# Padding of the expert row regions in DRAM: from a full fill before the scatters to a runtime fill behind each expert's last row

A Trainium2 kernel in raw Bass, reviewed for correctness before it was run.

## The reference

~~~python
import numpy as np
import jax
import jax.numpy as jnp
def _softmax(x, axis=-1):
    return jax.nn.softmax(x, axis=axis)
def _gelu(x):
    return jax.nn.gelu(x, approximate=True)
def _silu(x):
    return jax.nn.silu(x)
def _sigmoid(x):
    return jax.nn.sigmoid(x)
def _layernorm(x, axis=-1, eps=1e-05):
    m = jnp.mean(x, axis=axis, keepdims=True)
    v = jnp.var(x, axis=axis, keepdims=True)
    return (x - m) / jnp.sqrt(v + eps)
def _scatter_add(tgt, idx, src, axis=0):
    return tgt.at[idx].add(src)
def _segment_sum(src, seg, n):
    return jax.ops.segment_sum(src, seg, n)
kernel_name = 'mk_seq_postln_d1_jaxref_r8_c03fac'
def setup_inputs(seed: int=0):
    np.random.seed(seed)
    _w = jnp.asarray
    def _L0_attn_setup():
        import jax, jax.numpy as jnp
        import numpy as np
        HEADS = 4
        EPS = 1e-05
        GATE_LOGIT_NORMALIZER = 16.0
        B, N, D = (4, 256, 128)
        DK, DV, R = (128, 256, 16)
        def _gla_scan(q, k, v, gk):
            dk, dv = (q.shape[1], v.shape[1])
            def step(S, inp):
                q_t, k_t, v_t, g_t = inp
                S = S * jnp.exp(g_t)[:, None] + k_t[:, None] * v_t[None, :]
                return (S, q_t @ S)
            S0 = jnp.zeros((dk, dv), q.dtype)
            _, o = jax.lax.scan(step, S0, (q, k, v, gk))
            return o
        key = jax.random.key(seed)
        ks = jax.random.split(key, 10)
        s = 0.02
        return {'x': jax.random.normal(ks[0], (B, N, D), jnp.float32), 'Wq': jax.random.normal(ks[1], (D, DK), jnp.float32) * s, 'Wk': jax.random.normal(ks[2], (D, DK), jnp.float32) * s, 'Wv': jax.random.normal(ks[3], (D, DV), jnp.float32) * s, 'Wg': jax.random.normal(ks[4], (D, DV), jnp.float32) * s, 'Wgk1': jax.random.normal(ks[5], (D, R), jnp.float32) * s, 'Wgk2': jax.random.normal(ks[6], (R, DK), jnp.float32) * s, 'bgk2': jnp.zeros((DK,), jnp.float32), 'Wo': jax.random.normal(ks[7], (DV, D), jnp.float32) * s, 'g_norm_weight': jnp.ones((DV // HEADS,), jnp.float32)}
    _L0_attn_in = _L0_attn_setup()
    def _L0_ffn_setup():
        import jax, jax.numpy as jnp
        import numpy as np
        K = 2
        key = jax.random.key(seed)
        ks = jax.random.split(key, 7)
        B, S, D, E = (2, 256, 128, 8)
        H = 4 * D
        sd = 1.0 / np.sqrt(D)
        sh = 1.0 / np.sqrt(H)
        return {'x': jax.random.normal(ks[0], (B, S, D), jnp.float32), 'Wr': jax.random.normal(ks[1], (D, E), jnp.float32) * sd, 'br': jax.random.normal(ks[2], (E,), jnp.float32) * sd, 'W1': jax.random.normal(ks[3], (E, D, H), jnp.float32) * sd, 'b1': jax.random.normal(ks[4], (E, H), jnp.float32) * sd, 'W2': jax.random.normal(ks[5], (E, H, D), jnp.float32) * sh, 'b2': jax.random.normal(ks[6], (E, D), jnp.float32) * sh}
    _L0_ffn_in = _L0_ffn_setup()
    _d = {'L0_attn_x': _L0_attn_in['x'], 'L0_attn_Wq': _L0_attn_in['Wq'], 'L0_attn_Wk': _L0_attn_in['Wk'], 'L0_attn_Wv': _L0_attn_in['Wv'], 'L0_attn_Wg': _L0_attn_in['Wg'], 'L0_attn_Wgk1': _L0_attn_in['Wgk1'], 'L0_attn_Wgk2': _L0_attn_in['Wgk2'], 'L0_attn_bgk2': _L0_attn_in['bgk2'], 'L0_attn_Wo': _L0_attn_in['Wo'], 'L0_attn_g_norm_weight': _L0_attn_in['g_norm_weight'], 'L0_ffn_Wr': _L0_ffn_in['Wr'], 'L0_ffn_br': _L0_ffn_in['br'], 'L0_ffn_W1': _L0_ffn_in['W1'], 'L0_ffn_b1': _L0_ffn_in['b1'], 'L0_ffn_W2': _L0_ffn_in['W2'], 'L0_ffn_b2': _L0_ffn_in['b2']}
    _x0 = _d['L0_attn_x']
    _d['L0_attn_x'] = jax.random.normal(jax.random.fold_in(jax.random.key(seed), 1), (1, 2048, 128), dtype=_x0.dtype)
    del _x0
    return _d
def reference(L0_attn_x, L0_attn_Wq, L0_attn_Wk, L0_attn_Wv, L0_attn_Wg, L0_attn_Wgk1, L0_attn_Wgk2, L0_attn_bgk2, L0_attn_Wo, L0_attn_g_norm_weight, L0_ffn_Wr, L0_ffn_br, L0_ffn_W1, L0_ffn_b1, L0_ffn_W2, L0_ffn_b2):
    def _L0_attn_ref(x, Wq, Wk, Wv, Wg, Wgk1, Wgk2, bgk2, Wo, g_norm_weight):
        import jax, jax.numpy as jnp
        import numpy as np
        HEADS = 4
        EPS = 1e-05
        GATE_LOGIT_NORMALIZER = 16.0
        B, N, D = (4, 256, 128)
        DK, DV, R = (128, 256, 16)
        def _gla_scan(q, k, v, gk):
            dk, dv = (q.shape[1], v.shape[1])
            def step(S, inp):
                q_t, k_t, v_t, g_t = inp
                S = S * jnp.exp(g_t)[:, None] + k_t[:, None] * v_t[None, :]
                return (S, q_t @ S)
            S0 = jnp.zeros((dk, dv), q.dtype)
            _, o = jax.lax.scan(step, S0, (q, k, v, gk))
            return o
        b, n, d = x.shape
        h = HEADS
        dk = Wq.shape[1] // h
        dv = Wv.shape[1] // h
        split = lambda t, hd: t.reshape(b, n, h, hd).transpose(0, 2, 1, 3)
        q = split(x @ Wq, dk) * dk ** (-0.5)
        k = split(x @ Wk, dk)
        v = split(x @ Wv, dv)
        gk = jax.nn.log_sigmoid(x @ Wgk1 @ Wgk2 + bgk2) / GATE_LOGIT_NORMALIZER
        gk = split(gk, dk)
        o = jax.vmap(jax.vmap(_gla_scan))(q, k, v, gk)
        o = o.transpose(0, 2, 1, 3)
        g = (x @ Wg).reshape(b, n, h, dv)
        o = o * jax.lax.rsqrt(jnp.mean(o * o, axis=-1, keepdims=True) + EPS) * g_norm_weight
        o = o * (g * jax.nn.sigmoid(g))
        return o.reshape(b, n, h * dv) @ Wo
    def _L0_ffn_ref(x, Wr, br, W1, b1, W2, b2):
        import jax, jax.numpy as jnp
        import numpy as np
        K = 2
        E = Wr.shape[-1]
        scores = jnp.einsum('bsd,de->bse', x, Wr) + br
        _, topk_idx = jax.lax.top_k(scores, K)
        indicator = jax.nn.one_hot(topk_idx, E, dtype=scores.dtype).sum(-2)
        neg_inf = jnp.asarray(-jnp.inf, scores.dtype)
        weights = jax.nn.softmax(jnp.where(indicator > 0, scores, neg_inf), axis=-1)
        out = jnp.zeros_like(x)
        for i in range(E):
            xi = x * indicator[..., i:i + 1]
            h = jax.nn.relu(jnp.einsum('bsd,dh->bsh', xi, W1[i]) + b1[i])
            yi = jnp.einsum('bsh,hd->bsd', h, W2[i]) + b2[i]
            out = out + yi * weights[..., i:i + 1]
        return out
    x = L0_attn_x
    x = _layernorm(x + _L0_attn_ref(x, L0_attn_Wq, L0_attn_Wk, L0_attn_Wv, L0_attn_Wg, L0_attn_Wgk1, L0_attn_Wgk2, L0_attn_bgk2, L0_attn_Wo, L0_attn_g_norm_weight), axis=-1)
    x = _layernorm(x + _L0_ffn_ref(x, L0_ffn_Wr, L0_ffn_br, L0_ffn_W1, L0_ffn_b1, L0_ffn_W2, L0_ffn_b2), axis=-1)
    return x
_drawn_inputs = setup_inputs
def setup_inputs(seed=0):
    import zlib
    import numpy as np
    out = dict(_drawn_inputs(seed))
    spreads = {'L0_attn_bgk2': (0.0, 2.0), 'L0_attn_g_norm_weight': (1.0, 0.556)}
    factors = {'L0_attn_Wgk1': 27.575, 'L0_attn_Wgk2': 23.258}
    for name, (base, spread) in spreads.items():
        noise = np.random.default_rng([zlib.crc32(name.encode()), seed]).standard_normal(out[name].shape)
        drawn = base * np.exp(spread * noise) if base else spread * noise
        out[name] = jnp.asarray(drawn.astype(out[name].dtype))
    for name, factor in factors.items():
        out[name] = (out[name] * factor).astype(out[name].dtype)
    return out
~~~

## The kernel before

This version passed the check below.

Parts that the change does not touch are left out, as marked.

~~~python
from contextlib import ExitStack
import concourse.bass as bass
from concourse import mybir
F32 = mybir.dt.float32
BF16 = mybir.dt.bfloat16
I32 = mybir.dt.int32
U32 = mybir.dt.uint32
ACT = mybir.ActivationFunctionType
ALU = mybir.AluOpType
AX_X = mybir.AxisListType.X
P = 128
HEADS = 4
EPS = 1e-5
GATE_NORMALIZER = 16.0
GROUP = 512
SAFE = 64.0
TOP = 2
FT = 2
AHEAD = 10
IDLE_PRODUCTS = 3
HELD = 13
W1S = 3
LOWER = 3
EARLY_TILES = 10
def build(nc, x, Wq, Wk, Wv, Wg, Wgk1, Wgk2, bgk2, Wo, g_norm, Wr, br, W1, b1, W2, b2, out):
    _, N, D = x.shape
    R = Wgk1.shape[1]
    DV = Wv.shape[1]
    E = Wr.shape[1]
    H = W1.shape[2]
    dk = P // HEADS
    dv = DV // HEADS
    T = N // P
    NG = N // GROUP
    TG = GROUP // P
    MID = P // 2 - 1
    HC = H // P
    DVC = DV // P
    NB = T // 2
    CAP = N + P
    ROW = D + 2
    SLOTS = (TOP * N - E) // P + E
    EARLY = (TOP * P * EARLY_TILES - E * (P - 1) + P - 1) // P
    EARLY_BATCHES = EARLY_TILES // 2
# ... lines 45 to 47 left out
    rows = nc.dram_tensor("expert_rows", [E * CAP, ROW], F32, kind="Internal").ap()
    results = nc.dram_tensor("expert_results", [TOP * N, D], F32, kind="Internal").ap()
    results_tok = results.rearrange("(p j k) d -> p j (k d)", p=P, k=TOP)
    with ExitStack() as ctx:
        def sb(name, shape, dt=F32):
            return ctx.enter_context(nc.sbuf_tensor(name, shape, dt))
        def sem(name):
            return ctx.enter_context(nc.semaphore(name))
# ... lines 56 to 64 left out
        gnorm_sb = sb("gnorm_sb", [P, 1])
        wr_sb = sb("wr_sb", [P, E])
        br_sb = sb("br_sb", [P, E])
        b1_in = sb("b1_in", [E * HC, P])
        b1_sb = sb("b1_sb", [P, E * HC])
        w2_sb = sb("w2_sb", [P, E, HC * D])
        b2_sb = sb("b2_sb", [P, E, D])
        ident = sb("ident", [P, P])
        causal = sb("causal", [P, P])
        keep = sb("keep", [P, P], I32)
        before = sb("before", [P, P])
        before_count = sb("before_count", [P, P], BF16)
        ones_count = sb("ones_count", [P, P], BF16)
        head_pick = sb("head_pick", [P, HEADS])
        block_ones = sb("block_ones", [P, P])
        seg = sb("seg", [P, GROUP])
        eps_sb = sb("eps_sb", [P, 1])
        expert_id = sb("expert_id", [P, E])
        expert_row = sb("expert_row", [P, E])
        slot_id = sb("slot_id", [P, SLOTS])
        pad_row = sb("pad_row", [P, ROW])
        xT = sb("xT", [P, N])
        wgk1T = sb("wgk1T", [R, P])
        wgk = sb("wgk", [P, P])
        wo_sb = sb("wo_sb", [P, DVC, D + E])
        centre = sb("centre", [P, P])
        wrc = sb("wrc", [P, E])
        early = sb("cum_and_q", [P, 2, N])
        cum, qT = early[:, 0, :], early[:, 1, :]
        w1_sb = early[:, :, :].rearrange("p a n -> p (a n)")
        assert E * H == 2 * N
        kT = sb("kT", [P, N])
        gT = sb("gT", [P, N])
        dist = sb("dist", [P, 2, GROUP])
        eq = sb("eq", [P, 2, GROUP])
        ek = sb("ek", [P, 2, GROUP])
        rest = sb("rest", [P, T])
        hop = sb("hop", [P, T])
        carry = sb("carry", [P, T])
        qm = sb("qm", [P, N])
        km = sb("km", [P, N])
        soft, zb = qm, km
        qc = sb("qc", [P, N])
# ... lines 108 to 121 left out
        rstd = sb("rstd", [P, 2, 1])
        xr = sb("xr", [P, T, TOP, ROW])
        score = sb("score", [P, T, E])
        top8 = sb("top8", [P, T, 8])
# ... lines 126 to 145 left out
        pair_slot = sb("pair_slot", [P, 1])
        in_slot = sb("in_slot", [P, SLOTS])
        table = sb("table", [1, 2, SLOTS], I32)
        xg = sb("xg", [P, HELD, ROW])
        w1_buf = [km[:, n * H:(n + 1) * H] for n in range(W1S)]
        xgT, yb = (kT[:, 3 * D * n:3 * D * (n + 1)].rearrange("p (u d) -> p u d", d=D) for n in range(2))
# ... lines 152 to 164 left out
        worst = sb("worst", [1, 1])
        wide_flag = sb("wide_flag", [1, 1], I32)
        decay, outer, states, q_states = qm, km, qc, qc
        v_col = xr[:, :, 0, 0:D].rearrange("p t (h k) -> p t h k", k=dk)
        v_heads = v_sb[:, :, :].rearrange("p t (h v) -> p t h v", v=dv)
        psum = ctx.enter_context(nc.psum_tensor("psum", [P, 8, 512], F32))
# ... lines 171 to 180 left out
        s_seed = sem("constants_zeroed")
        s_const = sem("constants_made")
        s_dinit = sem("vector_buffers_set")
        s_job = sem("projection_in_psum")
# ... lines 185 to 222 left out
        s_rstd = sem("rstd_done")
        s_x1 = sem("x1_done")
        s_centre = sem("centring_matrix_made")
        s_woT_bank = sem("output_weights_transposed")
        s_woT = sem("output_weights_transposed_copied")
        s_wrc = sem("centred_router_copied")
        s_wol = sem("output_to_logit_weights_done")
        s_score = sem("score_kept")
        s_top = sem("top8_found")
        s_topat = sem("top_indices_found")
        s_hot = sem("one_hot_done")
        s_sofar = sem("running_hits_done")
        s_egap = sem("exp_gap_done")
        s_log_sum = sem("log_weight_sum_done")
        s_w1st = sem("first_weight_done")
        s_weight = sem("weights_done")
        s_place0 = sem("places_taken")
        s_placed = sem("places_picked")
        s_slot = sem("slots_done")
        s_xcopy = sem("second_rows_copied")
        s_pad = sem("rows_padded")
        s_scat_early = sem("early_rows_scattered")
        s_scat_late = sem("late_rows_scattered")
        s_pair = sem("pair_constant")
        s_early_count = sem("early_counts_in_psum")
        s_early_pos = sem("early_positions_in_psum")
        s_early_entries = sem("early_entries_in_psum")
        s_early_step = sem("early_table_step")
        s_early_table = sem("early_table_done")
        s_late_pos = sem("late_positions_in_psum")
        s_late_entries = sem("late_entries_in_psum")
        s_late_step = sem("late_table_step")
        s_late_table = sem("late_table_done")
        s_xg = [sem(f"rows_gathered{u}") for u in range(HELD)]
        s_w1 = sem("w1_loaded")
        s_w1_slot = sem("w1_copied_for_slot")
        s_gt = sem("rows_transposed")
        s_gT = sem("rows_transposed_copied")
        s_ha = sem("hidden_lower_in_psum")
        s_hb = sem("hidden_upper_in_psum")
        s_hTa = sem("hidden_lower_done")
        s_hTb = sem("hidden_upper_done")
        s_ye = sem("expert_out_in_psum")
# ... lines 266 to 297 left out
        def wide(ap, n):
            return ap.unsqueeze(2).to_broadcast([ap.shape[0], ap.shape[1], n])
        V_STEPS = 5 + 2 * NG
        V_END = 1 + dv * V_STEPS
        AGE_O, AGE_GATE, AGE_OUT, AGE_ROW, AGE_PLACE = 1, 2, 3, 4, 4
        ROUNDS = T + AGE_PLACE
# ... lines 304 to 312 left out
            t = i - lag
            return t // 2 if 0 <= t < T and t % 2 else None
        EARLY_ROUND = T
        FIRST_ROWS = ROUNDS - 2
        assert EARLY_ROUND >= 2 * EARLY_BATCHES + AGE_PLACE
        def out_bank(i):
            return bank[4 + 2 * (i % 2)]
        def hot_of(b):
            return pile[:, b, 1:1 + 2 * TOP, :].rearrange("p (t k) e -> p t k e", k=TOP)
        def expert_of(engine, i):
            return engine.value_load(table[0:1, 0, i:i + 1], min_val=0, max_val=E - 1)
        block = ctx.enter_context(nc.Block())
        @block.sync
        def _(sp):
            for g in range(NG):
                sp.dma_start(x_sb[:, g * TG:(g + 1) * TG, 0:D], x_tok[:, g * TG:(g + 1) * TG, :]).then_inc(s_x[g], 16)
            sp.dma_start(wv_sb[:, :], Wv).then_inc(s_vgw, 16)
            sp.dma_start(wg_sb[:, :], Wg).then_inc(s_vgw, 16)
            sp.dma_start(wo_in[:, :, :], Wo.rearrange("(c p) d -> p c d", p=P)).then_inc(s_wo, 16)
            for c in range(P // dv):
                sp.dma_start(gnorm_sb[c * dv:(c + 1) * dv, :], g_norm.rearrange("(p a) -> p a", a=1)).then_inc(s_wo, 16)
            sp.wait_ge(s_const, 4)
            for e in range(E):
                sp.dma_start(rows[e * CAP:(e + 1) * CAP, :].rearrange("(n p) c -> p n c", p=P),
                             pad_row[:, :].unsqueeze(1).to_broadcast([P, CAP // P, ROW])).then_inc(s_pad, 16)
            sp.dma_start(w2_sb[:, :, :].rearrange("p e (j d) -> p e j d", d=D),
                         W2.rearrange("e (j p) d -> p e j d", p=P)).then_inc(s_w2, 16)
            sp.dma_start(b2_sb[:, :, :], b2.partition_broadcast(P)).then_inc(s_w2, 16)
            sp.wait_ge(s_qm, NG)
            for x in range(E):
                sp.dma_start(w1_sb[:, x * H:(x + 1) * H], W1[x, :, :]).then_inc(s_w1, 16)
            def gather(i):
                u = i % HELD
                if i == 0:
                    sp.wait_ge(s_early_table, 2)
                elif i == EARLY:
                    sp.wait_ge(s_late_table, 2)
                r = sp.value_load(table[0:1, 1, i:i + 1], min_val=0, max_val=E * CAP - P)
                if i == 0:
                    sp.wait_ge(s_scat_early, 16 * TOP * EARLY_TILES)
                elif i == EARLY:
                    sp.wait_ge(s_scat_late, 16 * TOP * (T - EARLY_TILES))
                if i >= HELD:
                    sp.wait_ge(s_out[(i - HELD) % AHEAD], ((i - HELD) // AHEAD + 1) * 16)
                sp.dma_start(xg[:, u, :], rows[bass.ds(r, P), :]).then_inc(s_xg[u], 16)
            for i in range(SLOTS):
                gather(i)
            for u in range(AHEAD):
                sp.wait_ge(s_out[u], 16 * len(range(u, SLOTS, AHEAD)))
            for g in range(T // FT):
                sp.dma_start(ysum[:, g * FT:(g + 1) * FT, :], results_tok[:, g * FT:(g + 1) * FT, :]).then_inc(s_ysum[g], 16)
            for g in range(T // FT):
                sp.wait_ge(s_result_even, g + 1)
                sp.wait_ge(s_result_odd, g + 1)
                sp.dma_start(out_rows[:, g * FT:(g + 1) * FT, :], result[:, g * FT:(g + 1) * FT, :]).then_inc(s_stored, 16)
            sp.wait_ge(s_stored, 16 * (T // FT))
        @block.gpsimd
        def _(pool):
            pool.memset(ident[:, :], 0.0).then_inc(s_seed, 1)
            pool.memset(causal[:, :], 1.0).then_inc(s_seed, 1)
            pool.memset(before[:, :], 1.0).then_inc(s_seed, 1)
            pool.memset(head_pick[:, :], 0.0).then_inc(s_seed, 1)
            pool.memset(block_ones[:, :], 0.0).then_inc(s_seed, 1)
            pool.memset(pad_row[:, :], 0.0).then_inc(s_seed, 1)
            n = [0]
            def const(ins):
                n[0] += 1
                ins.then_inc(s_const, 1)
                pool.wait_ge(s_const, n[0])
            pool.wait_ge(s_seed, 6)
            const(pool.affine_select(out=ident[:, :], in_=ident[:, :], compare_op=ALU.not_equal, fill=1.0,
# ... lines 384 to 388 left out
            def count_up(ap, pattern, base, channel):
                const(pool.iota(ap, pattern=pattern, base=base, channel_multiplier=channel,
                                allow_small_or_imprecise_dtypes=True))
            count_up(pad_row[:, ROW - 1:ROW].bitcast(U32), [[1, 1]], TOP * N, 1)
            for h in range(HEADS):
                const(pool.memset(head_pick[h * dk:(h + 1) * dk, h:h + 1], 1.0))
            for c in range(P // dv):
                const(pool.memset(block_ones[c * dv:(c + 1) * dv, c * dv:(c + 1) * dv], 1.0))
            count_up(expert_id[:, :], [[1, E]], 0, 0)
            count_up(expert_row[:, :], [[CAP, E]], 0, 0)
            count_up(pair_id[:, :], [[1, 1]], 0, 1)
            count_up(slot_id[:, :], [[1, SLOTS]], 0, 0)
            count_up(xr[:, :, :, ROW - 1].bitcast(U32), [[TOP * P, T], [1, TOP]], 0, TOP)
            pool.wait_ge(s_job, at["xT", NG - 1] + 1)
            pool.tensor_scalar(x_sb[:, :, 0:D], x_sb[:, :, 0:D], 0.5, None, ALU.mult).then_inc(s_xhalf, 1)
# ... lines 404 to 415 left out
                if t >= 2:
                    pool.wait_ge(s_og, t - 1)
                pool.tensor_tensor(rgate[:, t % 2, :, :], rrms[:, t % 2, :, :], gate[:, :, t * P:(t + 1) * P],
                                   ALU.mult).then_inc(s_rg, 1)
            def scatter_rows(t):
                for k in range(TOP):
                    pool.indirect_dma_start(out=rows[:, :], in_=xr[:, t, k, :], in_offset=None,
                                            out_offset=bass.IndirectOffsetOnAxis(ap=slot[:, t, k:k + 1], axis=0)
                                            ).then_inc(s_scat_early if t < EARLY_TILES else s_scat_late, 16)
            pool.wait_ge(s_jact, n_act)
            for i in range(ROUNDS + 2):
                t = at_age(i, AGE_GATE)
                if t is not None:
                    gate_over_rms(t)
                if TG <= i + 2 < T:
                    scale_k(i + 2)
                b = batch_at(i, AGE_PLACE + 1)
                if b is not None:
                    pool.wait_ge(s_slot, b + 1)
                    pool.wait_ge(s_weight, b + 1)
                    pool.wait_ge(s_xcopy, 2 * (b + 1))
                    if b == 0:
                        pool.wait_ge(s_pad, 16 * E)
                    scatter_rows(2 * b)
                b = batch_at(i, AGE_PLACE + 2)
                if b is not None:
                    scatter_rows(2 * b + 1)
            def scatter_results(i):
                u, r = i % AHEAD, i % HELD
                pool.wait_ge(s_xg[r], (i // HELD + 1) * 16)
                if i >= AHEAD:
                    pool.wait_ge(s_out[u], (i // AHEAD) * 16)
                pool.wait_ge(s_yw, i + 1)
                pool.indirect_dma_start(out=results[:, :], in_=yw[:, u, :], in_offset=None,
                                        bounds_check=TOP * N - 1, oob_is_err=False,
                                        out_offset=bass.IndirectOffsetOnAxis(ap=xg[:, r, ROW - 1:ROW].bitcast(U32), axis=0)
                                        ).then_inc(s_out[u], 16)
            for i in range(SLOTS):
                scatter_results(i)
            for g in range(T // FT):
                t = slice(g * FT, (g + 1) * FT)
                pool.wait_ge(s_ysum[g], 16)
                pool.tensor_tensor(acc[:, t, :], ysum[:, t, 0:D], ysum[:, t, D:2 * D], ALU.add).then_inc(s_acc, 1)
        @block.scalar
        def _(act):
# ... lines 461 to 504 left out
            act.wait_ge(s_flag, 1)
            too_wide = act.value_load(wide_flag[0:1, 0:1], min_val=0, max_val=1)
            with act.If(too_wide):
                act.wait_ge(s_qm, 1)
# ... lines 509 to 558 left out
            def hidden_lower(i):
                h = i % 3
                if i == 0:
                    act.wait_ge(s_early_table, 2)
                elif i == EARLY:
                    act.wait_ge(s_late_table, 2)
                e = expert_of(act, i)
# ... lines 566 to 568 left out
                for n in range(LOWER):
                    act.activation(hT[:, h, n, :], bank[2 * (i % 2)][:, n * P:(n + 1) * P], ACT.Relu,
                                   bias=b1_sb[:, bass.ds(e * HC + n, 1)]).then_inc(s_hTa, 1)
            def act_step(i):
                hidden_lower(i)
                if i + 2 < SLOTS:
                    copy_rows(i + 2)
            for i in range(ROUNDS):
# ... lines 577 to 591 left out
                if i == FIRST_ROWS:
                    copy_rows(0)
                    copy_rows(1)
            for i in range(SLOTS):
                act_step(i)
            def normalize_odd(g):
# ... lines 598 to 611 left out
        def _(dve):
# ... lines 613 to 620 left out
            dve.memset(seg[:, 0::P], 0.0).then_inc(s_dinit, 1)
            dve.wait_ge(s_const, 3)
            dve.tensor_copy(before_count[:, :], before[:, :]).then_inc(s_dinit, 1)
            dve.tensor_copy(keep[:, :], causal[:, :]).then_inc(s_dinit, 1)
# ... lines 625 to 627 left out
            def take_z(g):
# ... lines 629 to 631 left out
                dve.tensor_scalar(zb[:, g * GROUP:(g + 1) * GROUP], bank_of("z", g), bgk2_sb[:, 0:1], None,
                                  ALU.add).then_inc(s_jdve, 1)
            take_xT(0)
            dve.wait_ge(s_job, at["wgk1T", 0] + 1)
# ... lines 636 to 646 left out
            def log_decays(g):
# ... lines 648 to 654 left out
                if g == 0:
                    dve.wait_ge(s_dinit, 10)
                dve.tensor_tensor_scan(cum[:, c], seg[:, :], gT[:, c], 0.0, ALU.mult, ALU.add).then_inc(s_cum, 1)
                dve.wait_ge(s_cum, g + 1)
                dve.tensor_tensor(rest[:, t], cg[:, :, P - 1], cg[:, :, MID], ALU.subtract).then_inc(s_rest, 1)
# ... lines 660 to 681 left out
            dve.wait_ge(s_rest, NG)
            dve.tensor_tensor(hop[:, 1:T], rest[:, 0:T - 1], tiles(cum[:, :])[:, 1:T, MID], ALU.add).then_inc(s_hop, 1)
            scale_q(0)
            dve.wait_ge(s_span, 2 * NG)
# ... lines 686 to 693 left out
            dve.tensor_scalar(wo_sb[:, :, 0:D], wo_in[:, :, :], gnorm_sb[:, 0:1], 0.5, ALU.mult, ALU.mult).then_inc(s_wo2, 1)
            dve.tensor_scalar(centre[:, :], ident[:, :], -1.0 / D, None, ALU.add).then_inc(s_centre, 1)
            pair_step = [0]
            def pair_const(ins):
                pair_step[0] += 1
                ins.then_inc(s_pair, 1)
                dve.wait_ge(s_pair, pair_step[0])
            dve.wait_ge(s_const, 15)
            pair_const(dve.tensor_reduce(pair_pick[:, :], ident[:, :].rearrange("p (n e) -> p e n", e=E), AX_X, ALU.add))
            pair_const(dve.tensor_tensor(pair_pick_id[:, :], pair_pick[:, :], expert_id[:, :], ALU.mult))
            pair_const(dve.tensor_reduce(pair_value[:, 0:1], pair_pick_id[:, :], AX_X, ALU.add))
            pair_const(dve.tensor_tensor(pair_n[:, :], pair_id[:, :], pair_value[:, 0:1], ALU.subtract))
            pair_const(dve.tensor_scalar(pair_first[:, :], pair_n[:, :], float(P // E), None, ALU.mult))
            pair_const(dve.tensor_scalar(pair_next[:, :], pair_first[:, :], float(P), None, ALU.add))
            pair_const(dve.tensor_scalar(pair_value[:, 1:2], pair_value[:, 0:1], float(CAP), float(P - CAP), ALU.mult, ALU.add))
            pair_const(dve.tensor_tensor(pair_value[:, 1:2], pair_value[:, 1:2], pair_first[:, :], ALU.add))
            dve.wait_ge(s_flag, 1)
            too_wide = dve.value_load(wide_flag[0:1, 0:1], min_val=0, max_val=1)
            with dve.If(too_wide):
                with dve.Fori(0, dv) as v:
                    turn = v * V_STEPS + 1
                    dve.wait_ge(s_turn, turn)
                    dve.tensor_scalar(v_col, v_heads[:, :, :, bass.ds(v, 1)].to_broadcast([P, T, HEADS, dk]),
                                      1.0, None, ALU.mult).then_inc(s_turn, 1)
                    for g in range(NG):
# ... lines 719 to 721 left out
                    dve.wait_ge(s_turn, turn + 2 + NG)
                    dve.tensor_tensor_scan(states[:, :], decay[:, :], outer[:, :], 0.0, ALU.mult, ALU.add).then_inc(s_turn, 1)
                    for g in range(NG):
                        c = slice(g * GROUP, (g + 1) * GROUP)
                        dve.wait_ge(s_turn, turn + 3 + NG + g)
                        dve.tensor_tensor(q_states[:, c], qT[:, c], states[:, c], ALU.mult).then_inc(s_turn, 1)
                    dve.wait_ge(s_turn, turn + 4 + 2 * NG)
                    dve.tensor_scalar(v_heads[:, :, :, bass.ds(v, 1)].rearrange("p t h a -> p t (h a)"),
                                      bank[4][:, 0:T * HEADS].rearrange("p (t h) -> p t h", h=HEADS),
                                      1.0, None, ALU.mult).then_inc(s_turn, 1)
# ... lines 732 to 740 left out
            def mask_scores(t):
                dve.wait_ge(s_a, t + 1)
                if t >= 2:
                    dve.wait_ge(s_o, t - 1)
                dve.copy_predicated(aT[:, t % 2, :, :], keep[:, :].unsqueeze(1).to_broadcast([P, HEADS, P]),
                                    psum[:, 0:HEADS, 0:P]).then_inc(s_aT, 1)
            def residual(t):
                if t == 0:
                    dve.wait_ge(s_xhalf, 1)
                dve.tensor_tensor(res[:, t % 2, :], bank[7][:, 256:256 + D + E], x_sb[:, t, :], ALU.add).then_inc(s_res, 1)
            def update_state(t):
                if t >= 2:
# ... lines 753 to 755 left out
                else:
                    dve.wait_ge(s_state, t)
                    dve.scalar_tensor_tensor(state[:, t % 2, :], state[:, (t - 1) % 2, :], carry[:, t:t + 1],
                                             bank[7][:, 0:DV], ALU.mult, ALU.add).then_inc(s_state, 1)
            def take_score(t):
                b = t % 2
                dve.wait_ge(s_rstd, t + 1)
                dve.scalar_tensor_tensor(score[:, t, :], res[:, b, D:D + E], rstd[:, b, :], br_sb[:, :], ALU.mult,
                                         ALU.add).then_inc(s_score, 1)
            def take_stats(t):
                dve.wait_ge(s_res, t + 1)
# ... lines 767 to 795 left out
            def one_hot(b):
                tt = slice(2 * b, 2 * b + 2)
                dve.wait_ge(s_topat, 2 * b + 2)
                dve.tensor_tensor(hot_of(b), expert_id[:, :].unsqueeze(1).unsqueeze(1).to_broadcast([P, 2, TOP, E]),
                                  top_at[:, tt, 0:TOP].unsqueeze(3).to_broadcast([P, 2, TOP, E]), ALU.is_equal).then_inc(s_hot, 1)
            def count_hits(b):
                dve.wait_ge(s_hot, b + 1)
                if b:
                    dve.wait_ge(s_sofar, b)
                with nc.allow_low_precision(reason="counts up to the number of tiles are exact"):
                    dve.tensor_reduce(pile[:, b + 1, 0, :], pile[:, b, :, :].rearrange("p r e -> p e r"), AX_X, ALU.add).then_inc(s_sofar, 1)
            def weigh(b):
                tt = slice(2 * b, 2 * b + 2)
                dve.wait_ge(s_w1st, b + 1)
                dve.tensor_tensor(xr[:, tt, 1, D], egap[:, tt], xr[:, tt, 0, D], ALU.mult).then_inc(s_weight, 1)
            def take_places(b):
                tt = slice(2 * b, 2 * b + 2)
                dve.tensor_tensor(place[:, tt, :], bank[7][:, 400:400 + 2 * E].rearrange("p (t e) -> p t e", e=E),
                                  expert_row[:, :].unsqueeze(1).to_broadcast([P, 2, E]), ALU.add).then_inc(s_place0, 1)
            def pick_places(b):
                tt = slice(2 * b, 2 * b + 2)
                dve.wait_ge(s_place0, b + 1)
                dve.tensor_tensor(placed[:, tt, :, :], hot_of(b), place[:, tt, :].unsqueeze(2).to_broadcast([P, 2, TOP, E]),
                                  ALU.mult).then_inc(s_placed, 1)
            def sum_places(b):
                tt = slice(2 * b, 2 * b + 2)
                dve.wait_ge(s_placed, b + 1)
                with nc.allow_low_precision(reason="one whole number and zeros"):
                    dve.tensor_reduce(slot[:, tt, :], placed[:, tt, :, :], AX_X, ALU.add).then_inc(s_slot, 1)
            early_step, late_step = [0], [0]
            def early_chain(ins):
                early_step[0] += 1
                ins.then_inc(s_early_step, 1)
                dve.wait_ge(s_early_step, early_step[0])
            def late_chain(ins):
                late_step[0] += 1
                ins.then_inc(s_late_step, 1)
                dve.wait_ge(s_late_step, late_step[0])
            def early_pairs():
                dve.wait_ge(s_early_count, 1)
                early_chain(dve.tensor_tensor(pair_counts[:, :], bank[3][:, 0:E], pair_pick[:, :], ALU.mult))
                early_chain(dve.tensor_reduce(pair_count[:, :], pair_counts[:, :], AX_X, ALU.add))
                early_chain(dve.tensor_tensor(pair_full[:, :], pair_count[:, :], pair_next[:, :], ALU.is_ge))
            def early_slots():
                dve.wait_ge(s_early_pos, 1)
                early_chain(dve.tensor_copy(pair_slot[:, :], bank[3][:, E:E + 1]))
                early_chain(dve.tensor_scalar(in_slot[:, 0:EARLY], slot_id[:, 0:EARLY], pair_slot[:, 0:1], pair_full[:, 0:1],
                                              ALU.is_equal, ALU.mult))
                early_chain(dve.tensor_scalar(pair_taken[:, :], pair_slot[:, :], float(EARLY), pair_full[:, 0:1], ALU.is_lt, ALU.mult))
            def early_table():
                dve.wait_ge(s_early_entries, 1)
                for k, base in enumerate((0, CAP - P)):
                    dve.tensor_scalar(table[:, k, 0:EARLY], bank[3][0:1, 64 * (k + 1):64 * (k + 1) + EARLY], float(base), None,
                                      ALU.add).then_inc(s_early_table, 1)
            def late_pairs():
                late_chain(dve.tensor_tensor(pair_counts[:, :], bank[7][:, 432:432 + E], pair_pick[:, :], ALU.mult))
                late_chain(dve.tensor_reduce(pair_count[:, :], pair_counts[:, :], AX_X, ALU.add))
                late_chain(dve.tensor_tensor(pair_used[:, :], pair_count[:, :], pair_first[:, :], ALU.is_gt))
                late_chain(dve.tensor_tensor(pair_late[:, :], pair_used[:, :], pair_taken[:, :], ALU.subtract))
            def late_slots():
                dve.wait_ge(s_late_pos, 1)
                late_chain(dve.tensor_copy(pair_slot[:, :], bank[7][:, 440:441]))
                late_chain(dve.tensor_scalar(in_slot[:, EARLY:SLOTS], slot_id[:, 0:SLOTS - EARLY], pair_slot[:, 0:1], pair_late[:, 0:1],
                                             ALU.is_equal, ALU.mult))
            def late_table():
                dve.wait_ge(s_late_entries, 1)
                for k, base in enumerate((0, CAP - P)):
                    dve.tensor_scalar(table[:, k, EARLY:SLOTS], bank[7][0:1, 64 * k:64 * k + SLOTS - EARLY], float(base), None,
                                      ALU.add).then_inc(s_late_table, 1)
            slot_expert = {}
            def copy_w1(i):
                if i == 0:
                    dve.wait_ge(s_early_table, 2)
                    dve.wait_ge(s_w1, 16 * E)
                elif i == EARLY:
                    dve.wait_ge(s_late_table, 2)
                e = slot_expert[i] = expert_of(dve, i)
                if i >= W1S:
                    dve.wait_ge(s_hb, i - W1S + 1)
                dve.tensor_copy(w1_buf[i % W1S], w1_sb[:, bass.ds(e * H, H)]).then_inc(s_w1_slot, 1)
            def hidden_upper(i):
                h = i % 3
# ... lines 878 to 881 left out
                for n in range(LOWER, HC):
                    dve.tensor_scalar(hT[:, h, n, :], bank[2 * (i % 2) + 1][:, (n - LOWER) * P:(n - LOWER + 1) * P],
                                      b1_sb[:, bass.ds(e * HC + n, 1)], 0.0, ALU.add, ALU.max).then_inc(s_hTb, 1)
            def weighted(i):
                h, u = i % 3, i % AHEAD
                e = slot_expert.pop(i)
                dve.wait_ge(s_ye, i + 1)
                dve.tensor_tensor(yb[:, h, :], out_bank(i)[:, 0:D], b2_sb[:, bass.ds(e, 1), :].rearrange("p a d -> p (a d)"),
                                  ALU.add).then_inc(s_yb, 1)
                dve.wait_ge(s_yb, i + 1)
                if i >= AHEAD:
                    dve.wait_ge(s_out[u], (i // AHEAD) * 16)
                r = i % HELD
                dve.scalar_tensor_tensor(yw[:, u, :], yb[:, h, :], xg[:, r, D:D + 1], xg[:, r, 0:D],
                                         ALU.mult, ALU.add).then_inc(s_yw, 1)
            def dve_step(i):
                if i + W1S < SLOTS:
                    copy_w1(i + W1S)
                if i + 1 < SLOTS:
                    hidden_upper(i + 1)
                weighted(i)
            dve.wait_ge(s_jact, n_act)
            dve.memset(bank[7][:, 0:DV], 0.0).then_inc(s_blank, 1)
            dve.wait_ge(s_router, 32)
            dve.wait_ge(s_const, 15)
            for i in range(ROUNDS + 1):
                scored = batch_at(i, AGE_OUT)
# ... lines 909 to 936 left out
                take(update_state, AGE_O)
                take(gate_o, AGE_GATE)
                take(take_score, AGE_OUT)
                take(normalize, AGE_OUT)
                take_batch(find_max, scored)
                take_batch(find_index, scored)
                take_batch(one_hot, scored)
                if i == 0:
                    copy_woT()
                if i == 1:
                    take_logit_weights()
                if i in groups_begun:
                    distances(groups_begun[i])
                if i in groups_ended:
                    scale_q(groups_ended[i])
                if i == EARLY_ROUND:
                    early_slots()
            copy_w1(2)
            dve.wait_ge(s_w2, 32)
            hidden_upper(0)
            dve_step(0)
            late_pairs()
            dve_step(1)
            late_slots()
            dve_step(2)
            late_table()
            for i in range(3, SLOTS):
                dve_step(i)
            def normalize_even(g):
                n = g * FT
                dve.wait_ge(s_frs, g + 1)
                dve.scalar_tensor_tensor(fshift[:, g:g + 1], fmv[:, n + 1, 0:1], -1.0, frstd[:, n + 1:n + 2], ALU.mult,
                                         ALU.mult).then_inc(s_fshift, 1)
                dve.tensor_scalar(result[:, n, :], acc[:, n, :], fmv[:, n, 0:1], frstd[:, n:n + 1],
                                  ALU.subtract, ALU.mult).then_inc(s_result_even, 1)
            for g in range(T // FT):
                t = slice(g * FT, (g + 1) * FT)
                dve.wait_ge(s_acc, g + 1)
                for n in range(g * FT, (g + 1) * FT):
                    dve.bn_stats(fstats[:, n, :], acc[:, n, :]).then_inc(s_fst, 1)
                for n in range(g * FT, (g + 1) * FT):
                    dve.wait_ge(s_fst, n + 1)
                    dve.bn_aggr(fmv[:, n, :], fstats[:, n, :]).then_inc(s_fmv, 1)
# ... lines 980 to 983 left out
        def _(pe):
            mm = nc.tensor.matmul
            def job(kind, g):
# ... lines 987 to 991 left out
                if kind == "xT":
                    pe.wait_ge(s_x[g], 16)
                    if g == 0:
                        pe.wait_ge(s_const, 1)
                    for u in range(TG):
                        last = nc.tensor.transpose(b[:, u * P:(u + 1) * P], x_sb[:, g * TG + u, 0:D], ident[:, :])
# ... lines 998 to 1027 left out
            for i, (kind, g, _) in enumerate(jobs):
                if i == len(jobs) - 2:
                    pe.wait_ge(s_flag, 1)
                    too_wide = pe.value_load(wide_flag[0:1, 0:1], min_val=0, max_val=1)
                job(kind, g)
            spare = len(jobs) % 8
# ... lines 1034 to 1195 left out
            def expert_out(i):
                h = i % 3
                if i == EARLY:
                    pe.wait_ge(s_late_table, 2)
                w2_all = w2_sb[:, :, :].rearrange("p e c -> p (e c)")
# ... lines 1201 to 1205 left out
                for n in range(HC):
                    last = mm(out_bank(i)[:, 0:D], hT[:, h, n, :], w2_all[:, bass.ds(first + n * D, D)],
                              start=(n == 0), stop=(n == HC - 1))
                last.then_inc(s_ye, 1)
            def pe_step(i):
                if i + 1 < SLOTS:
                    hidden(i + 1)
                if i + 2 < SLOTS:
                    transpose_rows(i + 2)
                expert_out(i)
# ... lines 1216 to 1222 left out
            def early_entries():
                pe.wait_ge(s_early_step, 5)
                for k in range(2):
                    last = mm(bank[3][0:1, 64 * (k + 1):64 * (k + 1) + EARLY], pair_value[:, k:k + 1], in_slot[:, 0:EARLY],
                              start=True, stop=True)
                last.then_inc(s_early_entries, 1)
# ... lines 1229 to 1231 left out
            def late_entries():
                pe.wait_ge(s_late_step, 6)
                for k in range(2):
                    last = mm(bank[7][0:1, 64 * k:64 * k + SLOTS - EARLY], pair_value[:, k:k + 1], in_slot[:, EARLY:SLOTS],
                              start=True, stop=True)
                last.then_inc(s_late_entries, 1)
# ... lines 1238 to 1265 left out
_INS = ['L0_attn_x', 'L0_attn_Wq', 'L0_attn_Wk', 'L0_attn_Wv', 'L0_attn_Wg', 'L0_attn_Wgk1', 'L0_attn_Wgk2', 'L0_attn_bgk2', 'L0_attn_Wo', 'L0_attn_g_norm_weight', 'L0_ffn_Wr', 'L0_ffn_br', 'L0_ffn_W1', 'L0_ffn_b1', 'L0_ffn_W2', 'L0_ffn_b2']
_OUTS = [((1, 2048, 128), 'float32')]
def kernel(**inputs):
# ... lines 1269 to 1274 left out
    for name in _INS:
        a = _np.ascontiguousarray(inputs[name])
        arrays[f"in_{name}_dram"] = a
        args.append(nc.dram_tensor(f"in_{name}_dram", a.shape, _mybir.dt.from_np(a.dtype), kind="ExternalInput").ap())
    for i, (shape, dtype) in enumerate(_OUTS):
        dt = _mybir.dt.from_np(_np.dtype(dtype))
        args.append(nc.dram_tensor(f"out_{i}_dram", shape, dt, kind="ExternalOutput").ap())
# ... lines 1282 to 1286 left out
~~~

## The change

The kernel used to fill all of `expert_rows` with padding rows before any token row could be scattered. Now the scatters start without that wait. Once the final counts are known, the vector engine writes each expert's end row to `region_end`, and the sync engine stores one block of 128 padding rows there, which is enough to complete the expert's last partial tile. Early gathers read only full tiles and need no padding, so only the gathers from slot `EARLY` on wait for `s_pad`.

~~~diff
--- before.py
+++ after.py
@@ -82,8 +82,9 @@
         expert_id = sb("expert_id", [P, E])
         expert_row = sb("expert_row", [P, E])
         slot_id = sb("slot_id", [P, SLOTS])
         pad_row = sb("pad_row", [P, ROW])
+        region_end = sb("region_end", [1, E], I32)
         xT = sb("xT", [P, N])
         wgk1T = sb("wgk1T", [R, P])
         wgk = sb("wgk", [P, P])
         wo_sb = sb("wo_sb", [P, DVC, D + E])
@@ -240,8 +241,9 @@
         s_placed = sem("places_picked")
         s_slot = sem("slots_done")
         s_xcopy = sem("second_rows_copied")
         s_pad = sem("rows_padded")
+        s_ends = sem("region_ends_known")
         s_scat_early = sem("early_rows_scattered")
         s_scat_late = sem("late_rows_scattered")
         s_pair = sem("pair_constant")
         s_early_count = sem("early_counts_in_psum")
@@ -330,18 +332,20 @@
             sp.dma_start(wg_sb[:, :], Wg).then_inc(s_vgw, 16)
             sp.dma_start(wo_in[:, :, :], Wo.rearrange("(c p) d -> p c d", p=P)).then_inc(s_wo, 16)
             for c in range(P // dv):
                 sp.dma_start(gnorm_sb[c * dv:(c + 1) * dv, :], g_norm.rearrange("(p a) -> p a", a=1)).then_inc(s_wo, 16)
-            sp.wait_ge(s_const, 4)
-            for e in range(E):
-                sp.dma_start(rows[e * CAP:(e + 1) * CAP, :].rearrange("(n p) c -> p n c", p=P),
-                             pad_row[:, :].unsqueeze(1).to_broadcast([P, CAP // P, ROW])).then_inc(s_pad, 16)
             sp.dma_start(w2_sb[:, :, :].rearrange("p e (j d) -> p e j d", d=D),
                          W2.rearrange("e (j p) d -> p e j d", p=P)).then_inc(s_w2, 16)
             sp.dma_start(b2_sb[:, :, :], b2.partition_broadcast(P)).then_inc(s_w2, 16)
             sp.wait_ge(s_qm, NG)
             for x in range(E):
                 sp.dma_start(w1_sb[:, x * H:(x + 1) * H], W1[x, :, :]).then_inc(s_w1, 16)
+            def pad_ends():
+                sp.wait_ge(s_const, 4)
+                sp.wait_ge(s_ends, 1)
+                for e in range(E):
+                    r = sp.value_load(region_end[0:1, e:e + 1], min_val=0, max_val=E * CAP - P)
+                    sp.dma_start(rows[bass.ds(r, P), :], pad_row[:, :]).then_inc(s_pad, 16)
             def gather(i):
                 u = i % HELD
                 if i == 0:
                     sp.wait_ge(s_early_table, 2)
@@ -350,13 +354,17 @@
                 r = sp.value_load(table[0:1, 1, i:i + 1], min_val=0, max_val=E * CAP - P)
                 if i == 0:
                     sp.wait_ge(s_scat_early, 16 * TOP * EARLY_TILES)
                 elif i == EARLY:
+                    sp.wait_ge(s_pad, 16 * E)
                     sp.wait_ge(s_scat_late, 16 * TOP * (T - EARLY_TILES))
                 if i >= HELD:
                     sp.wait_ge(s_out[(i - HELD) % AHEAD], ((i - HELD) // AHEAD + 1) * 16)
                 sp.dma_start(xg[:, u, :], rows[bass.ds(r, P), :]).then_inc(s_xg[u], 16)
-            for i in range(SLOTS):
+            for i in range(EARLY):
+                gather(i)
+            pad_ends()
+            for i in range(EARLY, SLOTS):
                 gather(i)
             for u in range(AHEAD):
                 sp.wait_ge(s_out[u], 16 * len(range(u, SLOTS, AHEAD)))
             for g in range(T // FT):
@@ -433,10 +441,8 @@
                 if b is not None:
                     pool.wait_ge(s_slot, b + 1)
                     pool.wait_ge(s_weight, b + 1)
                     pool.wait_ge(s_xcopy, 2 * (b + 1))
-                    if b == 0:
-                        pool.wait_ge(s_pad, 16 * E)
                     scatter_rows(2 * b)
                 b = batch_at(i, AGE_PLACE + 2)
                 if b is not None:
                     scatter_rows(2 * b + 1)
@@ -846,8 +852,10 @@
                 dve.wait_ge(s_early_entries, 1)
                 for k, base in enumerate((0, CAP - P)):
                     dve.tensor_scalar(table[:, k, 0:EARLY], bank[3][0:1, 64 * (k + 1):64 * (k + 1) + EARLY], float(base), None,
                                       ALU.add).then_inc(s_early_table, 1)
+            def region_ends():
+                dve.tensor_tensor(region_end[:, :], bank[7][0:1, 432:432 + E], expert_row[0:1, :], ALU.add).then_inc(s_ends, 1)
             def late_pairs():
                 late_chain(dve.tensor_tensor(pair_counts[:, :], bank[7][:, 432:432 + E], pair_pick[:, :], ALU.mult))
                 late_chain(dve.tensor_reduce(pair_count[:, :], pair_counts[:, :], AX_X, ALU.add))
                 late_chain(dve.tensor_tensor(pair_used[:, :], pair_count[:, :], pair_first[:, :], ALU.is_gt))
@@ -954,8 +962,9 @@
             copy_w1(2)
             dve.wait_ge(s_w2, 32)
             hidden_upper(0)
             dve_step(0)
+            region_ends()
             late_pairs()
             dve_step(1)
             late_slots()
             dve_step(2)
~~~

## The check

The check is the build for the chip, then a run in the instruction-level simulator with its race detector on. The run must end, and the outputs must be finite and agree with the reference within bounds. The ways it can end:

A. it passes
B. a data race: two accesses to the same memory (SBUF, PSUM or DRAM) that nothing orders, a PSUM bank conflict among them
C. a semaphore race: a wait that different increments can meet, or an increment or clear that is not ordered with a wait and can change what the wait sees
D. deadlock or hang: instructions wait on each other for ever, whether the build finds the cycle, the simulator stops, or the run times out
E. NaN or inf turns up in an output or on the way
F. wrong values: finite, but they differ from the reference by more than the check allows
G. a read of memory that was never written or still holds another tile's data, or an access out of bounds
H. the build refuses the kernel: no space, an operand or instruction that the hardware rules do not allow, or a check of the builder such as low-precision accumulation
I. the chip stops the program with an error

## The review, before the run

**Coverage of `rows` (most risk).** Before, every row of `rows` was written by padding. Now the only writers are the scatters, covering `[e*CAP, e*CAP+count_e)`, and `pad_ends`, covering the next 128 rows. Each gather must stay inside that union.

- Early slots: `EARLY = (2560 - 1016 + 127)//128 = 13`. At least 13 full tiles always exist, because the sum of `floor(c/128)` is at least 1544/128. `pair_full` admits only full tiles, and gather 0 waits for `16 * TOP * EARLY_TILES`. Safe.
- Used late slots: `pair_used` needs `count > 128n`, so the tile ends below `count + 128`. Safe.
- Unused late slots: `SLOTS = 4088//128 + 8 = 39` is the worst case. The number used is the sum of `ceil(c_e/128)`. With 4096 pairs over eight roughly balanced experts this is about 36. All 39 are used only if the eight tail gaps sum to 896 of a possible 1016.

For an unused slot, `in_slot` has an all-zero column, so the matmul in `late_entries` gives 0. `late_table` then adds the base `CAP - P = 2048`, so `gather(i)` reads `rows[2048:2176]`, the tail of expert 0's region. That tail was always padding before, since a count cannot pass 2048. Now `pad_ends` writes expert 0 only at `count_0 .. count_0+127`, roughly rows 512 to 640. Nothing writes row 2048 onward unless expert 0 takes almost every token. `for i in range(EARLY, SLOTS)` runs these gathers unconditionally.

The simulator's fill is NaN, so `xg` receives NaN in its features, weight and index. The transpose, hidden layer, `weighted` and `yw` then all run on NaN. A NaN pattern read as `U32` lies above `TOP*N - 1`, so `bounds_check` with `oob_is_err=False` would probably drop the results before the output. The NaN still passes through several engines. On a chip the stale index could be a valid row. This place deserves the least trust.

**Ordering of `rows`.** Late scatters and pad stores are unordered, but touch disjoint rows at run time. Early gathers read rows below the early count, also disjoint from the pads. Unordered early gathers and late scatters already existed. Late gathers wait for `s_pad` at `16 * E`, and eight stores add 16 each.

**`region_end`.** The vector engine writes it, and the sync engine reads it after `s_ends >= 1`. Its PSUM source, `bank[7][0:1, 432:432+E]`, is the operand `late_pairs` reads immediately afterwards, so the same earlier waits cover it. The next PE write into bank 7 follows late-chain steps issued after this read. The instruction has one PSUM and one SBUF input, which the Trainium skill's PSUM page allows. Values are whole numbers, at most 7*2176+2048 = 17280, equal to `max_val`. They are exact in fp32 and int32.

**Deadlock.** The sync engine issues gathers 0 to 12 before waiting on `s_ends`. `HELD` is 13, so none of them waits on `s_out`. `dve_step(0)` needs only early rows and weights already queued ahead on the sync engine. `region_ends` therefore runs, and gather 13 follows. No cycle.

**Semaphores.** `s_ends` has one increment and one wait. No shown scatter still waits on `s_pad`.

**Weights.** `w2_sb` and `b2_sb` load earlier into their own buffers. The `w1_sb` load still waits for `s_qm`.

**`pad_row`.** It is the fourth constant and `pad_ends` keeps `s_const >= 4`. Its indices from 4096 up are dropped.

**Space and build.** 32 bytes per partition and one semaphore are added. Float-to-int32 output already occurs in `table`.

The doubt that remains is how the unwritten read is reported: as NaN at an instruction, as an unwritten read, or not at all.

A 0.09, B 0.04, C 0.01, D 0.02, E 0.45, F 0.03, G 0.33, H 0.02, I 0.01

Forecast: E

## The result

The version produced NaN or inf.

~~~text
NonfiniteError: expert_rows has 16640 nan elements, 100%
~~~

## The repair

A later version passed the same check. Against the failing version:

~~~diff
--- before.py
+++ after.py
@@ -327,41 +327,42 @@
         @block.sync
         def _(sp):
             for g in range(NG):
                 sp.dma_start(x_sb[:, g * TG:(g + 1) * TG, 0:D], x_tok[:, g * TG:(g + 1) * TG, :]).then_inc(s_x[g], 16)
             sp.dma_start(wv_sb[:, :], Wv).then_inc(s_vgw, 16)
             sp.dma_start(wg_sb[:, :], Wg).then_inc(s_vgw, 16)
             sp.dma_start(wo_in[:, :, :], Wo.rearrange("(c p) d -> p c d", p=P)).then_inc(s_wo, 16)
             for c in range(P // dv):
                 sp.dma_start(gnorm_sb[c * dv:(c + 1) * dv, :], g_norm.rearrange("(p a) -> p a", a=1)).then_inc(s_wo, 16)
+            sp.wait_ge(s_const, 4)
+            sp.dma_start(rows[CAP - P:CAP, :], pad_row[:, :]).then_inc(s_pad, 16)
             sp.dma_start(w2_sb[:, :, :].rearrange("p e (j d) -> p e j d", d=D),
                          W2.rearrange("e (j p) d -> p e j d", p=P)).then_inc(s_w2, 16)
             sp.dma_start(b2_sb[:, :, :], b2.partition_broadcast(P)).then_inc(s_w2, 16)
             sp.wait_ge(s_qm, NG)
             for x in range(E):
                 sp.dma_start(w1_sb[:, x * H:(x + 1) * H], W1[x, :, :]).then_inc(s_w1, 16)
             def pad_ends():
-                sp.wait_ge(s_const, 4)
                 sp.wait_ge(s_ends, 1)
                 for e in range(E):
                     r = sp.value_load(region_end[0:1, e:e + 1], min_val=0, max_val=E * CAP - P)
                     sp.dma_start(rows[bass.ds(r, P), :], pad_row[:, :]).then_inc(s_pad, 16)
             def gather(i):
                 u = i % HELD
                 if i == 0:
                     sp.wait_ge(s_early_table, 2)
                 elif i == EARLY:
                     sp.wait_ge(s_late_table, 2)
                 r = sp.value_load(table[0:1, 1, i:i + 1], min_val=0, max_val=E * CAP - P)
                 if i == 0:
                     sp.wait_ge(s_scat_early, 16 * TOP * EARLY_TILES)
                 elif i == EARLY:
-                    sp.wait_ge(s_pad, 16 * E)
+                    sp.wait_ge(s_pad, 16 * (E + 1))
                     sp.wait_ge(s_scat_late, 16 * TOP * (T - EARLY_TILES))
                 if i >= HELD:
                     sp.wait_ge(s_out[(i - HELD) % AHEAD], ((i - HELD) // AHEAD + 1) * 16)
                 sp.dma_start(xg[:, u, :], rows[bass.ds(r, P), :]).then_inc(s_xg[u], 16)
             for i in range(EARLY):
                 gather(i)
             pad_ends()
             for i in range(EARLY, SLOTS):
                 gather(i)
~~~

## Which parts matter

Each of these was run through the same check:

- only the part of the repair at lines 336 to 336 (from `sp.dma_start(w2_sb[:, :, :].rearrange("p e (j d) -> p e j d", d=D),`) of the failing version: failed with a semaphore race ("SemaphoreRace: SP (I-384) waits for semaphore $174 rows_padded >= 128, which can be met by SP (I-273) (incremented it to 32), SP (I-287) (incremented it to 48), SP (I-301) (incremented it to 64), SP (I-315) (incremented it to 80), SP (I-329) (incremented it to 96), SP (I-343) (incremented it to 112), SP (I-357) (incremented it to 128) and also by SP (I-287) (incremented it to 48), SP (I-301) (incremented it to 64), SP (I-315) (incremented it to 80), SP (I-329) (incremented it to 96), SP (I-343) (incremented it to 112), SP (I-357) (incremented it to 128),")
- only the part of the repair at lines 343 to 343 (from `sp.wait_ge(s_const, 4)`) of the failing version: produced NaN or inf, as before
- only the part of the repair at lines 358 to 358 (from `sp.wait_ge(s_pad, 16 * E)`) of the failing version: deadlocked ("DeadlockException: Deadlock detected! / simulate(): machine quiescent with 5 timeline(s) still parked — deadlock: /   core 0 I-1093: parked on SemWait { wait: SyncWait { sync_type: semaphore, id: 211, ant_name: Some("expert_out_weighted"), wait_mode: sem_ge_imm, wait_value: Some(12), wait_reg: None }, receive_overhead_ns: 8 }")
- the repair without its part at lines 336 to 336 (from `sp.dma_start(w2_sb[:, :, :].rearrange("p e (j d) -> p e j d", d=D),`) of the failing version: deadlocked ("DeadlockException: Deadlock detected! / simulate(): machine quiescent with 5 timeline(s) still parked — deadlock: /   core 0 I-1092: parked on SemWait { wait: SyncWait { sync_type: semaphore, id: 211, ant_name: Some("expert_out_weighted"), wait_mode: sem_ge_imm, wait_value: Some(12), wait_reg: None }, receive_overhead_ns: 8 }")
- the repair without its part at lines 343 to 343 (from `sp.wait_ge(s_const, 4)`) of the failing version: passed the check
- the repair without its part at lines 358 to 358 (from `sp.wait_ge(s_pad, 16 * E)`) of the failing version: failed with a semaphore race ("SemaphoreRace: SP (I-383) waits for semaphore $174 rows_padded >= 128, which can be met by SP (I-272) (incremented it to 32), SP (I-286) (incremented it to 48), SP (I-300) (incremented it to 64), SP (I-314) (incremented it to 80), SP (I-328) (incremented it to 96), SP (I-342) (incremented it to 112), SP (I-356) (incremented it to 128) and also by SP (I-286) (incremented it to 48), SP (I-300) (incremented it to 64), SP (I-314) (incremented it to 80), SP (I-328) (incremented it to 96), SP (I-342) (incremented it to 112), SP (I-356) (incremented it to 128),")

## Why

The fault is that the change removed the only write to a block of rows that unused slots still read.

Before, the loop over `rows[e * CAP:(e + 1) * CAP, :]` filled all of `expert_rows` with padding. Now expert `e` gets its scattered rows plus one store of 128 rows at `rows[bass.ds(r, P), :]`, where `r` is its end row.

The slot count is fixed: `SLOTS = (TOP * N - E) // P + E` = 4088 // 128 + 8 = 39. That is the worst case over all routings. A slot that no (expert, tile) pair takes has a zero column in `in_slot`, because `late_slots` multiplies the equality by `pair_late`. The matmul in `late_entries` then gives 0, and `late_table` adds the base `CAP - P` = 2048 in row 1 of `table`.

`for i in range(EARLY, SLOTS)` issues every late gather, so an unused slot reads `rows[2048:2176]`. A count cannot exceed 2048, so no token row of expert 0 lands there. The store behind expert 0 reaches the block only if its count is above 1920.

The message fits this exactly. `ROW` is 130 and `P` is 128, and 128 × 130 = 16640, so one whole gather source was NaN ("100%"). A slot in use would hold at least one real row, because early slots are full tiles and late ones need a count above the tile's first row. The check stopped at the read of `expert_rows`, before any arithmetic on the data was reported.

The repair has two lines that matter together:

- The new store `sp.dma_start(rows[CAP - P:CAP, :], pad_row[:, :])` writes the default block. It adds a ninth increment of 16 to `s_pad`.
- The wait becomes `16 * (E + 1)` = 144, so all nine stores must land before the first late gather.

The run without the line-343 part passed, so these two parts suffice, the store's part including its own `sp.wait_ge(s_const, 4)`. Each alone fails:

- With the store alone, the wait stays at 128. The list starts at an increment to 32, so 16 was already counted, and seven further increments reach 128. One of the nine stores may still be in flight, and the detector reports a semaphore race. This run does not show separately whether the NaN was gone.
- With the wait alone, only 8 × 16 = 128 can ever arrive. The sync engine issues gathers 0 to 12, then the eight end stores, then stops in gather 13 at the wait for 144.
- The printed wait for 12 on `expert_out_weighted` fits `scatter_results(11)`, which needs `weighted(11)`. That step waits for `s_ye`, raised by `expert_out(11)`. In `pe_step(11)` the call `transpose_rows(13)` comes first. Its body and the semaphore's declaration are left out, so the link to gather 13 is a reading of the code order.

Moving `wait_ge(s_const, 4)` out of `pad_ends` cures nothing. Removed alone it still gave the NaN. The new copy before the early store protects the read of `pad_row`, and the old one was then redundant.

The repair is a cure: unused slots again read defined padding, whose indices start at `TOP * N` and are dropped by `bounds_check`. The evidence does not tell how many slots were unused or which one failed first. If expert 0's count exceeded 1920, the two padding stores would overlap; the shared rows would be zero in both except for the last column, whose indices differ unless the count is 2048 but are all at least `TOP * N`. That case was not run.

## On a chip

By the code it could do harm: the unused slot would carry whatever bytes the DRAM holds, and if the last column read as an index below 4096, the result scatter could overwrite a real result row with garbage. If the index were 4096 or larger, `bounds_check` would drop it. No skill page states what unwritten DRAM holds, so how often this happens is open.

## The review in hindsight

The review named the fault and the letter. The deciding step was asking what an unused slot reads: "the matmul in `late_entries` gives 0", then adding the base to get `rows[2048:2176]`, then checking that neither the scatters nor `pad_ends` write there. It also worked out that 39 slots are a worst case and that about 36 would be used, which makes the default read happen on an ordinary input.

One detail was looser than the outcome. The review followed the NaN through the transpose, hidden layer and `yw` and left open where it would be reported. The message names `expert_rows` itself with 16640 elements, so the source of the gather was enough. That uncertainty kept E at 0.45 against 0.33 for G. The finding itself was sound.

## What to carry to other kernels

When a full initialisation is replaced by a fill of only the parts in use, list every address a reader can form, including the default that an empty table entry decodes to. A loop with a fixed worst-case trip count still reads for its unused trips unless something skips them. When a store is added to a counted semaphore, raise the wait with it: a wait left low raced here, and a wait raised without the store deadlocked.
